# A change to a kernel

A Trainium2 kernel in Tile for eight cores. Each change is traced through the code before it is run; then its result is given, and at the end why.

## The inputs

From the reference program:

~~~python
kernel_name = 'mk_sandwich_d1_jaxref_r4_da796e'
~~~

The reference program's inputs, by name, type and shape, before any split over the cores:

~~~text
L0_attn_x: bfloat16 [8, 512, 512]
L0_attn_w_attn: bfloat16 [512, 1536]
L0_attn_b_attn: bfloat16 [1536]
L0_attn_w_proj: bfloat16 [512, 512]
L0_attn_b_proj: bfloat16 [512]
L0_ffn_w_fc: bfloat16 [2048, 512]
L0_ffn_w_proj: bfloat16 [512, 2048]
~~~

## The kernel

This version passes the check below.

~~~python
from contextlib import ExitStack
from concourse import mybir, bass
from concourse.libnrt import PhysicalAddress, get_dma_mask_from_physical, logical_to_physical_core_id
BF = mybir.dt.bfloat16
F32 = mybir.dt.float32
I32 = mybir.dt.int32
ACT = mybir.ActivationFunctionType
ALU = mybir.AluOpType
AX = mybir.AxisListType
ET = mybir.EngineType
T, E, H, HD, F = 512, 512, 16, 32, 2048
NT = T // 128
NE = E // 128
BUSY = (ET.PE, ET.Activation, ET.DVE, ET.Pool)
GROUPS = [list(range(8))]
ROOT_E = 22.625
V_SCALE = ROOT_E / E ** 0.5
def input_shard_spec():
    a = ("core_a", "core_b", "hbm")
    return {
        "L0_attn_x": (a, None, None),
        "L0_ffn_w_fc": (a, None),
        "L0_ffn_w_proj": (None, a),
    }
def kernel(tc, ins, outs):
    nc = tc.nc
    out = outs[0]
    V, S, G, PE = nc.vector, nc.scalar, nc.gpsimd, nc.tensor
    with ExitStack() as es:
        sb = es.enter_context(tc.sbuf_pool(name="sb", bufs=1))
        wk = es.enter_context(tc.sbuf_pool(name="wk", bufs=3))
        ps = es.enter_context(tc.psum_pool(name="ps", bufs=1))
        xin = ins["L0_attn_x"][0].rearrange("(i p) e -> p i e", p=128)
        wa = ins["L0_attn_w_attn"].rearrange("(c p) (w e) -> p c w e", p=128, w=3)
        x = [sb.tile([128, E], BF, name=f"x{i}") for i in range(NT)]
        wqk = [sb.tile([128, NE, 2, 256], BF, name=f"wqk{k}") for k in range(2)]
        wfc = sb.tile([128, 2, E], BF, name="wfc")
        wpj = sb.tile([128, NE, 256], BF, name="wpj")
        wv = sb.tile([128, NE, E], BF, name="wv")
        wo = sb.tile([128, NE, E], BF, name="wo")
        nc.sync.dma_start(out=x[0][:], in_=xin[:, 0, :])
        nc.scalar.dma_start(out=x[1][:], in_=xin[:, 1, :])
        nc.sync.dma_start(out=wqk[0][:, :, 0, :], in_=wa[:, :, 0, 0:256])
        nc.scalar.dma_start(out=wqk[0][:, :, 1, :], in_=wa[:, :, 1, 0:256])
        nc.sync.dma_start(out=wfc[:], in_=ins["L0_ffn_w_fc"].rearrange("(q p) d -> p q d", p=128))
        nc.sync.dma_start(out=wpj[:], in_=ins["L0_ffn_w_proj"].rearrange("(c p) h -> p c h", p=128))
        nc.sync.dma_start(out=wv[:], in_=wa[:, :, 2, :])
        nc.sync.dma_start(out=x[2][:], in_=xin[:, 2, :])
        nc.sync.dma_start(out=x[3][:], in_=xin[:, 3, :])
        nc.sync.dma_start(out=wqk[1][:, :, 0, :], in_=wa[:, :, 0, 256:512])
        nc.sync.dma_start(out=wqk[1][:, :, 1, :], in_=wa[:, :, 1, 256:512])
        nc.sync.dma_start(out=wo[:], in_=ins["L0_attn_w_proj"].rearrange("(c p) e -> p c e", p=128))
        ba = ins["L0_attn_b_attn"]
        bv = sb.tile([128, E], BF, name="bv")
        bqk_r = sb.tile([8, 128], BF, name="bqk_r")
        bo = sb.tile([1, E], BF, name="bo")
        es.enter_context(tc.manual_schedule(engines={ET.PE, ET.Activation, ET.DVE, ET.Pool}))
        wsrc = sb.tile([128, 512], BF, name="wsrc")
        V.memset(wsrc[:], 0.0)
        ident = sb.tile([128, 128], BF, name="ident")
        G.memset(ident[:], 0.0)
        G.affine_select(ident[:], ident[:], [[-1, 128]], ALU.not_equal, 1.0, base=0, channel_multiplier=1)
        nhalf = sb.tile([128, 8], F32, name="nhalf")
        G.memset(nhalf[:], -0.5)
        G.dma_start(out=bqk_r[:], in_=ba[0:1024].rearrange("(g p) -> g p", p=128))
        ones_f = sb.tile([128, 128], F32, name="ones_f")
        ones_b = sb.tile([128, 128], BF, name="ones_b")
        vaug = sb.tile([128, NT, H, HD + 1], BF, name="vaug")
        hT = [sb.tile([128, 16, 128], BF, name=f"hT{j}") for j in range(NT)]
        warm = ps.tile([128, 512], F32, name="warm", tag="mm", bufs=2)
        for _ in range(10):
            PE.matmul(warm[:], lhsT=wsrc[:, 0:128], rhs=wsrc[:], start=True, stop=True)
        def rsqrt(dst, src):
            G.tensor_tensor(dst, src, nhalf[:, 0:src.shape[-1]], ALU.pow)
        def transpose4(src4):
            t = ps.tile([128, 4, 128], BF, name="tp", tag="av", bufs=2)
            for c in range(4):
                PE.transpose(t[:, c, :], src4(c), ident[:])
            return t
        xnT = sb.tile([128, NE, T], BF, name="xnT")
        mv = sb.tile([128, NT, 2], F32, name="mv1")
        ve = sb.tile([128, NT], F32, name="ve1")
        r1 = [sb.tile([128, 1], F32, name=f"r1_{k}") for k in range(NT)]
        sums = sb.tile([128, 2], F32, name="sums")
        junk = sb.tile([128, 1024], BF, name="junk")
        xn = {}
        def ln_stats(i):
            st = wk.tile([128, 6], F32, name="st")
            V.bn_stats(st[:], x[i][:])
            V.bn_aggr(mv[:, i, :], st[:])
            V.tensor_scalar(ve[:, i:i + 1], mv[:, i, 1:2], 1e-5, None, ALU.add)
            rsqrt(r1[i][:], ve[:, i:i + 1])
        def ln_stats_act(i):
            S.activation(junk[:, 0:E], x[i][:], ACT.Copy, accum_out=sums[:, 0:1])
            S.activation(junk[:, 0:E], x[i][:], ACT.Square, accum_out=sums[:, 1:2])
        def ln_stats_act2(i):
            V.tensor_scalar(mv[:, i, 0:1], sums[:, 0:1], 1.0 / E, None, ALU.mult)
            m2 = wk.tile([128, 1], F32, name="m2")
            V.scalar_tensor_tensor(m2[:], mv[:, i, 0:1], 1.0, mv[:, i, 0:1], ALU.mult, ALU.mult)
            V.tensor_scalar(mv[:, i, 1:2], sums[:, 1:2], 1.0 / E, 1e-5, ALU.mult, ALU.add)
            V.tensor_tensor(ve[:, i:i + 1], mv[:, i, 1:2], m2[:], ALU.subtract)
            rsqrt(r1[i][:], ve[:, i:i + 1])
        def ln_apply(i):
            xn[i] = wk.tile([128, E], BF, name="xn", bufs=4)
            V.tensor_scalar(xn[i][:], x[i][:], mv[:, i, 0:1], r1[i][:], ALU.subtract, ALU.mult)
        def x_T(i, copy):
            t = transpose4(lambda c: xn[i][:, c * 128:(c + 1) * 128])
            copy(xnT[:, :, i * 128:(i + 1) * 128], t[:])
        def v_proj(i):
            p = ps.tile([128, E], F32, name="mm", tag="mm", bufs=2)
            for c in range(NE):
                PE.matmul(p[:], lhsT=xnT[:, c, i * 128:(i + 1) * 128], rhs=wv[:, c, :], start=c == 0, stop=c == NE - 1)
            V.scalar_tensor_tensor(vaug[:, i, :, 0:HD], p[:].rearrange("p (h d) -> p h d", d=HD), V_SCALE,
                                   bv[:].rearrange("p (h d) -> p h d", d=HD), ALU.mult, ALU.add)
        asum = sb.tile([128, 2], F32, name="asum")
        every_s = sb.tile([128, 8, 2], F32, name="every_s")
        bqk = sb.tile([128, 4, 2], F32, name="bqk")
        w1r = sb.tile([128, NE, 256], BF, name="w1r")
        w2r = sb.tile([128, 2, E], BF, name="w2r")
        ln_stats_act(1)
        ln_stats(0)
        ln_stats_act2(1)
        ln_apply(0)
        ln_apply(1)
        G.dma_start(out=bv[:], in_=ba[1024:1536].partition_broadcast(128))
        G.dma_start(out=bo[:], in_=ins["L0_attn_b_proj"][:].rearrange("(o e) -> o e", o=1))
        G.memset(vaug[:, :, :, HD:HD + 1], ROOT_E)
        G.memset(ones_f[:], 1.0)
        G.memset(ones_b[:], 1.0)
        x_T(0, S.copy)
        x_T(1, S.copy)
        tb = ps.tile([128, 8], BF, name="tb", tag="mm", bufs=2)
        PE.transpose(tb[:], bqk_r[:], ident[0:8, 0:8])
        V.tensor_copy(bqk[:], tb[:].rearrange("p (w g) -> p g w", w=2))
        S.activation(junk[:], wfc[:].rearrange("p c o -> p (c o)"), ACT.Abs, accum_out=asum[:, 0:1])
        S.activation(junk[:], wpj[:].rearrange("p c o -> p (c o)"), ACT.Abs, accum_out=asum[:, 1:2])
        with tc.collective(replica_groups=GROUPS, shared_outs=[every_s[:]], sems=1) as cc:
            cc.remote_dma_broadcast_einops(every_s[:], asum[:], remote_sem=cc.sems[0], repeat="R p f -> S p R f")
            cc.wait_inc(cc.sems[0], 16, acquire=[every_s[:]])
        qk = [sb.tile([128, 4, 2, 256], BF, name=f"qk{k}") for k in range(2)]
        O = [sb.tile([128, 2, E], BF, name=f"O{j}") for j in range(2)]
        ri_all = sb.tile([128, 16, 2, 2], F32, name="ri_all")
        def qk_proj(half, g):
            p = ps.tile([128, 2, 256], F32, name="mm", tag="mm", bufs=2)
            for which in range(2):
                w = wqk[g // 2][:, :, which, (g % 2) * 128:(g % 2 + 1) * 128]
                for c in range(NE):
                    PE.matmul(p[:, which, :], lhsT=w[:, c, :], rhs=xnT[:, c, half * 256:half * 256 + 256], start=c == 0, stop=c == NE - 1)
            V.tensor_tensor(qk[half][:, g], p[:], bqk[:, g, :].unsqueeze(2).to_broadcast([128, 2, 256]), ALU.add)
        class Unit:
            def __init__(self, g, pr, half):
                self.g, self.pr, self.half = g, pr, half
                self.q0 = half * 256
                tiles = [(i, max(self.q0, i * 128)) for i in range(2 * half + 2)]
                self.chunks = [tiles] if half == 0 else [tiles[0:2], tiles[2:4]]
                self.pt = {}
            def scores(self, n):
                g, pr, q0 = self.g, self.pr, self.q0
                ch = self.chunks[n]
                sc = ps.tile([128, 2, 512], F32, name="sc", tag="sc", bufs=2)
                p = wk.tile([128, 2, 512], BF, name="pt", bufs=6)
                off = 0
                for i, t0 in ch:
                    w = q0 + 256 - t0
                    for hh in range(2):
                        a = 32 * (2 * pr + hh)
                        PE.matmul(sc[:, hh, off:off + w], lhsT=qk[i // 2][a:a + 32, g, 1, (i % 2) * 128:(i % 2 + 1) * 128],
                                  rhs=qk[self.half][a:a + 32, g, 0, t0 - q0:256], start=True, stop=True, tile_position=(a, 0))
                    self.pt[i] = (p, off, t0)
                    off += w
                S.activation(p[:, :, 0:off], sc[:, :, 0:off], ACT.Exp)
                for i, t0 in ch:
                    if i * 128 >= q0:
                        o = self.pt[i][1]
                        G.affine_select(p[:, :, o:o + 128], p[:, :, o:o + 128], [[0, 2], [1, 128]], ALU.is_ge, 0.0, base=0, channel_multiplier=-1)
            def values(self):
                g, pr, half = self.g, self.pr, self.half
                bank = ps.tile([128, 512], F32, name="av", tag="av", bufs=2)
                av = bank[:, 0:4 * HD + 4].rearrange("p (j h d) -> p j h d", j=2, h=2)
                for _ in range(2):
                    PE.matmul(bank[:, 256:512], lhsT=wsrc[:, 0:128], rhs=wsrc[:, 0:256], start=True, stop=True)
                for jj in range(2):
                    j = 2 * half + jj
                    for hh in range(2):
                        for i in range(j + 1):
                            p, o, t0 = self.pt[i]
                            o += j * 128 - t0
                            PE.matmul(av[:, jj, hh, :], lhsT=p[:, hh, o:o + 128], rhs=vaug[:, i, 4 * g + 2 * pr + hh, :], start=i == 0, stop=i == j)
                ri = ri_all[:, half * 8 + 2 * g + pr]
                V.reciprocal(ri, av[:, :, :, HD])
                c0 = 128 * g + 64 * pr
                V.tensor_tensor(O[half][:, :, c0:c0 + 64].rearrange("p j (h d) -> p j h d", d=HD), av[:, :, :, 0:HD],
                                ri.unsqueeze(3).to_broadcast([128, 2, 2, HD]), ALU.mult)
        cnt = sb.tile([128, 1], F32, name="cnt")
        flag = sb.tile([1, 1], I32, name="flag")
        def count_safe():
            lo = wk.tile([128, 64], F32, name="lo", bufs=1)
            f = ri_all[:].rearrange("p u j h -> p (u j h)")
            V.tensor_scalar(lo[:], f, 2.0 ** -60, None, ALU.is_gt)
            V.scalar_tensor_tensor(lo[:], f, 2.0 ** 60, lo[:], ALU.is_lt, ALU.mult, accum_out=cnt[:])
        def set_flag():
            n = ps.tile([1, 1], F32, name="n", tag="av", bufs=2)
            PE.matmul(n[:], lhsT=cnt[:], rhs=ones_f[:, 0:1], start=True, stop=True)
            V.tensor_scalar(flag[:], n[:], 64.0 * 128 - 0.5, None, ALU.is_lt)
        def attention_true_max():
            for h in range(H):
                g, a = h // 4, 32 * (h % 4)
                for j in range(NT):
                    w = (j + 1) * 128
                    sc = ps.tile([128, 512], F32, name="sc1", tag="av", bufs=2)
                    for i in range(j + 1):
                        PE.matmul(sc[:, i * 128:(i + 1) * 128], lhsT=qk[j // 2][a:a + 32, g, 0, (j % 2) * 128:(j % 2 + 1) * 128],
                                  rhs=qk[i // 2][a:a + 32, g, 1, (i % 2) * 128:(i % 2 + 1) * 128], start=True, stop=True, tile_position=(a, 0))
                    s = wk.tile([128, E], F32, name="zz", bufs=2)
                    V.tensor_copy(s[:, 0:w], sc[:, 0:w])
                    G.affine_select(s[:, w - 128:w], s[:, w - 128:w], [[-1, 128]], ALU.is_ge, -3e38, base=0, channel_multiplier=1)
                    nm = wk.tile([128, 1], F32, name="nmu")
                    V.tensor_reduce(nm[:], s[:, 0:w], axis=AX.X, op=ALU.max)
                    V.tensor_scalar(nm[:], nm[:], -1.0, None, ALU.mult)
                    p = wk.tile([128, 2, 512], BF, name="pt", bufs=6)
                    S.activation(p[:, 0, 0:w], s[:, 0:w], ACT.Exp, bias=nm[:])
                    t = ps.tile([128, 4, 128], BF, name="tp", tag="av", bufs=2)
                    for i in range(j + 1):
                        PE.transpose(t[:, i, :], p[:, 0, i * 128:(i + 1) * 128], ident[:])
                    V.tensor_copy(p[:, 1, 0:w], t[:].rearrange("p i t -> p (i t)")[:, 0:w])
                    av = ps.tile([128, HD + 1], F32, name="av1", tag="av", bufs=2)
                    for i in range(j + 1):
                        PE.matmul(av[:], lhsT=p[:, 1, i * 128:(i + 1) * 128], rhs=vaug[:, i, h, :], start=i == 0, stop=i == j)
                    ri = wk.tile([128, 1], F32, name="mu2")
                    V.reciprocal(ri[:], av[:, HD:HD + 1])
                    V.tensor_scalar(O[j // 2][:, j % 2, h * HD:(h + 1) * HD], av[:, 0:HD], ri[:], None, ALU.mult)
        gam = sb.tile([128, 2], F32, name="gam")
        thr = sb.tile([128, 2], F32, name="thr")
        nthr = sb.tile([128, 2], F32, name="nthr")
        w1m = sb.tile([128, 1024], BF, name="w1m")
        w2m = sb.tile([128, 1024], BF, name="w2m")
        csm = sb.tile([128, 4], F32, name="csm")
        w1T = sb.tile([128, 8, 1024], BF, name="w1T")
        w2T = sb.tile([128, 8, 1024], BF, name="w2T")
        cs8 = sb.tile([128, 8, 4], F32, name="cs8")
        csb = sb.tile([128, E], F32, name="csb")
        def w_transposes(n):
            if n < 2:
                t = transpose4(lambda c: wfc[:, n, c * 128:(c + 1) * 128])
                V.tensor_copy(w1r[:, :, n * 128:(n + 1) * 128], t[:])
            else:
                q = n - 2
                t = transpose4(lambda c: wpj[:, c, q * 128:(q + 1) * 128])
                V.tensor_copy(w2r[:, q, :].rearrange("p (c o) -> p c o", o=128), t[:])
        tot = sb.tile([128, 2], F32, name="tot")
        def totals():
            V.tensor_reduce(tot[:], every_s[:].rearrange("p r f -> p f r"), axis=AX.X, op=ALU.add)
        def gammas():
            pg = ps.tile([128, 2], F32, name="pg", tag="av", bufs=2)
            PE.matmul(pg[:], lhsT=ones_f[:], rhs=tot[:], start=True, stop=True)
            V.tensor_scalar(gam[:], pg[:], 1.0 / (F * E), None, ALU.mult)
            V.tensor_scalar(thr[:], gam[:], 1e-6, 0.5, ALU.add, ALU.mult)
            V.tensor_scalar(nthr[:], thr[:], -1.0, None, ALU.mult)
        def ternary(k, src, dst):
            f = src[:].rearrange("p c o -> p (c o)")
            lt = wk.tile([128, 1024], BF, name="lt", bufs=1)
            V.tensor_scalar(lt[:], f, nthr[:, k:k + 1], None, ALU.is_lt)
            V.scalar_tensor_tensor(dst[:], f, thr[:, k:k + 1], lt[:], ALU.is_gt, ALU.subtract)
        def my_colsum():
            pc = ps.tile([128, 4], F32, name="pc", tag="av", bufs=2)
            for c in range(4):
                for q in range(2):
                    PE.matmul(pc[:, c:c + 1], lhsT=w2m[:, q * 512 + c * 128:q * 512 + c * 128 + 128], rhs=ones_b[:, 0:1], start=q == 0, stop=q == 1)
            V.tensor_copy(csm[:], pc[:])
        cs = sb.tile([128, 4], F32, name="cs")
        dg = sb.tile([128, 4, 128], F32, name="dg")
        def colsum_diag():
            V.tensor_reduce(cs[:], cs8[:].rearrange("p r c -> p c r"), axis=AX.X, op=ALU.add)
            for c in range(4):
                V.tensor_scalar(dg[:, c, :], ident[:], cs[:, c:c + 1], None, ALU.mult)
        def colsum():
            pcs = ps.tile([128, E], F32, name="pcs", tag="av", bufs=2)
            for c in range(4):
                PE.matmul(pcs[:, c * 128:(c + 1) * 128], lhsT=ones_f[:], rhs=dg[:, c, :], start=True, stop=True)
            V.tensor_copy(csb[:], pcs[:])
        x1 = [sb.tile([128, E], F32, name=f"x1_{j}") for j in range(NT)]
        mr = [sb.tile([128, 1], F32, name=f"mr{j}") for j in range(NT)]
        x2 = [sb.tile([128, E], BF, name=f"x2_{j}") for j in range(NT)]
        oT = [sb.tile([128, NE, 128], BF, name=f"oT{j}") for j in range(NT)]
        x2T = [sb.tile([128, NE, 128], BF, name=f"x2T{j}") for j in range(NT)]
        def stats(src):
            st = wk.tile([128, 6], F32, name="st")
            V.bn_stats(st[:], src)
            m = wk.tile([128, 2], F32, name="m")
            V.bn_aggr(m[:], st[:])
            return m
        pj = {}
        def bridge(j, tag="mm"):
            t = transpose4(lambda c: O[j // 2][:, j % 2, c * 128:(c + 1) * 128])
            V.tensor_copy(oT[j][:], t[:])
            yield
            if j not in pj:
                pj[j] = ps.tile([128, E], F32, name="mm", tag=tag, bufs=2)
            p = pj[j]
            for c in range(NE):
                PE.matmul(p[:], lhsT=oT[j][:, c, :], rhs=wo[:, c, :], start=c == 0, stop=False)
            PE.matmul(p[:], lhsT=ones_b[0:1, :], rhs=bo[:], start=False, stop=True)
            yield
            m = stats(p[:])
            v = wk.tile([128, 1], F32, name="v")
            V.tensor_scalar(v[:], m[:, 1:2], 1e-5, None, ALU.add)
            r = wk.tile([128, 1], F32, name="r")
            rsqrt(r[:], v[:])
            yield
            V.scalar_tensor_tensor(x1[j][:], p[:], r[:], x[j][:], ALU.mult, ALU.add)
            V.tensor_tensor(mr[j][:], m[:, 0:1], r[:], ALU.mult)
            m = stats(x1[j][:])
            v = wk.tile([128, 1], F32, name="v")
            V.tensor_scalar(v[:], m[:, 1:2], 1.0 + 1e-6, 1e-11, ALU.mult, ALU.add)
            r = wk.tile([128, 1], F32, name="r")
            rsqrt(r[:], v[:])
            yield
            V.tensor_scalar(x2[j][:], x1[j][:], m[:, 0:1], r[:], ALU.subtract, ALU.mult)
            yield
            t = transpose4(lambda c: x2[j][:, c * 128:(c + 1) * 128])
            V.tensor_copy(x2T[j][:], t[:])
            yield
        w1v = w1T[:].rearrange("p r (c q o) -> p r c q o", c=NE, q=2)
        w2v = w2T[:].rearrange("p r (q o) -> p r q o", q=2)
        res = [sb.tile([128, E], BF, name=f"res{j}") for j in range(NT)]
        h2 = {}
        def ffn1_up(j, k0, dst):
            for kk in range(4):
                k = k0 + kk
                for c in range(NE):
                    PE.matmul(dst[:, kk * 128:(kk + 1) * 128], lhsT=w1v[:, k // 2, c, k % 2, :], rhs=x2T[j][:, c, :], start=c == 0, stop=c == NE - 1)
        def gelu(j, k0, n, src):
            S.activation(hT[j][:, k0:k0 + n, :], src, ACT.Gelu, scale=gam[:, 0:1])
        def ffn1(j, half):
            sc = ps.tile([128, 2, 512], F32, name="sc", tag="sc", bufs=2)
            for q in range(2):
                ffn1_up(j, half * 8 + q * 4, sc[:, q, :])
            gelu(j, half * 8, 8, sc[:].rearrange("p b (k t) -> p (b k) t", t=128))
        def squares(j):
            if j not in h2:
                h2[j] = wk.tile([128, 16, 128], BF, name="h2", bufs=2)
            for half in range(2):
                h = hT[j][:, half * 8:half * 8 + 8, :]
                V.tensor_tensor(h2[j][:, half * 8:half * 8 + 8, :], h, h, ALU.mult)
        acc = {}
        def sums(j):
            gr = ps.tile([128, 2], F32, name="gr", tag="av", bufs=2)
            for n, src in ((0, hT[j]), (1, h2[j])):
                for k in range(16):
                    PE.matmul(gr[:, n:n + 1], lhsT=src[:, k, :], rhs=ones_b[:, 0:1], start=k == 0, stop=k == 15)
            acc[j, 0] = gr
        def product(j):
            if (j, 1) not in acc:
                acc[j, 1] = ps.tile([128, E], F32, name="mm", tag="mm", bufs=2)
            for k in range(16):
                PE.matmul(acc[j, 1][:], lhsT=hT[j][:, k, :], rhs=w2v[:, k // 2, k % 2, :], start=k == 0, stop=k == 15)
        def finish(j):
            gr, p = acc[j, 0], acc[j, 1]
            nmu = wk.tile([128, 1], F32, name="nmu")
            V.tensor_scalar(nmu[:], gr[:, 0:1], -1.0 / F, None, ALU.mult)
            mu2 = wk.tile([128, 1], F32, name="mu2")
            V.tensor_scalar(mu2[:], nmu[:], nmu[:], -1e-6, ALU.mult, ALU.add)
            v = wk.tile([128, 1], F32, name="v")
            V.scalar_tensor_tensor(v[:], gr[:, 1:2], 1.0 / F, mu2[:], ALU.mult, ALU.subtract)
            r = wk.tile([128, 1], F32, name="r")
            rsqrt(r[:], v[:])
            z = wk.tile([128, E], F32, name="z", bufs=2)
            V.scalar_tensor_tensor(z[:], csb[:], nmu[:], p[:], ALU.mult, ALU.add)
            m = stats(z[:])
            cj = wk.tile([128, 1], F32, name="cj")
            V.tensor_scalar(cj[:], r[:], gam[:, 1:2], None, ALU.mult)
            c2 = wk.tile([128, 1], F32, name="c2")
            V.tensor_tensor(c2[:], cj[:], cj[:], ALU.mult)
            v2 = wk.tile([128, 1], F32, name="v2")
            V.tensor_scalar(v2[:], m[:, 1:2], c2[:], 1e-5, ALU.mult, ALU.add)
            r2 = wk.tile([128, 1], F32, name="r2")
            rsqrt(r2[:], v2[:])
            g = wk.tile([128, 1], F32, name="g")
            V.tensor_tensor(g[:], r2[:], cj[:], ALU.mult)
            nk = wk.tile([128, 1], F32, name="nk")
            V.scalar_tensor_tensor(nk[:], m[:, 0:1], g[:], mr[j][:], ALU.mult, ALU.add)
            zz = wk.tile([128, E], F32, name="zz", bufs=2)
            V.tensor_scalar(zz[:], z[:], g[:], nk[:], ALU.mult, ALU.subtract)
            V.tensor_tensor(res[j][:], zz[:], x1[j][:], ALU.add)
        units = {(g, pr, h): Unit(g, pr, h) for g in range(4) for pr in range(2) for h in range(2)}
        A = lambda g, pr: units[g, pr, 0]
        B = lambda g, pr: units[g, pr, 1]
        br = [bridge(j) for j in range(NT)]
        step = lambda j: next(br[j])
        qk_proj(0, 0)
        qk_proj(0, 1)
        A(0, 0).scores(0)
        A(0, 1).scores(0)
        ln_stats(2)
        ln_stats(3)
        V.tensor_scalar(bv[:], bv[:], V_SCALE, None, ALU.mult)
        v_proj(0)
        A(1, 0).scores(0)
        v_proj(1)
        A(1, 1).scores(0)
        qk_proj(0, 2)
        A(0, 0).values()
        ln_apply(2)
        ln_apply(3)
        A(0, 1).values()
        A(2, 0).scores(0)
        qk_proj(0, 3)
        A(2, 1).scores(0)
        A(1, 0).values()
        w_transposes(0)
        w_transposes(1)
        totals()
        x_T(2, S.copy)
        x_T(3, S.copy)
        A(1, 1).values()
        A(3, 0).scores(0)
        gammas()
        w_transposes(2)
        w_transposes(3)
        A(3, 1).scores(0)
        qk_proj(1, 0)
        ternary(0, w1r, w1m)
        A(2, 0).values()
        v_proj(2)
        A(2, 1).values()
        B(0, 0).scores(0)
        A(3, 0).values()
        with tc.collective(replica_groups=GROUPS, shared_outs=[w1T[:], w2T[:], cs8[:]], sems=3) as cc:
            cc.remote_dma_broadcast_einops(w1T[:], w1m[:], remote_sem=cc.sems[0], repeat="R p f -> S p R f")
            ternary(1, w2r, w2m)
            B(0, 0).scores(1)
            A(3, 1).values()
            v_proj(3)
            B(0, 1).scores(0)
            step(0)
            qk_proj(1, 1)
            B(0, 1).scores(1)
            my_colsum()
            cc.remote_dma_broadcast_einops(w2T[:], w2m[:], remote_sem=cc.sems[1], repeat="R p f -> S p R f")
            cc.remote_dma_broadcast_einops(cs8[:], csm[:], remote_sem=cc.sems[2], repeat="R p f -> S p R f")
            cc.wait_inc(cc.sems[0], 16, acquire=[w1T[:]])
            cc.wait_inc(cc.sems[1], 16, acquire=[w2T[:]])
            cc.wait_inc(cc.sems[2], 16, acquire=[cs8[:]])
        B(0, 0).values()
        step(0)
        step(0)
        B(1, 0).scores(0)
        step(1)
        B(1, 0).scores(1)
        B(0, 1).values()
        qk_proj(1, 2)
        B(1, 1).scores(0)
        step(0)
        B(1, 1).scores(1)
        step(1)
        step(1)
        B(1, 0).values()
        step(0)
        B(2, 0).scores(0)
        qk_proj(1, 3)
        B(2, 0).scores(1)
        B(1, 1).values()
        step(1)
        B(2, 1).scores(0)
        step(0)
        B(2, 1).scores(1)
        B(2, 0).values()
        step(1)
        B(3, 0).scores(0)
        colsum_diag()
        B(3, 0).scores(1)
        B(2, 1).values()
        step(1)
        early = [ps.tile([128, 512], F32, name="mm", tag="mm", bufs=2) for _ in range(2)]
        ffn1_up(0, 0, early[0][:])
        B(3, 1).scores(0)
        B(3, 1).scores(1)
        B(3, 0).values()
        colsum()
        ffn1_up(0, 4, early[1][:])
        gelu(0, 0, 4, early[0][:].rearrange("p (k t) -> p k t", t=128))
        gelu(0, 4, 4, early[1][:].rearrange("p (k t) -> p k t", t=128))
        B(3, 1).values()
        count_safe()
        step(2)
        step(3)
        ffn1(0, 1)
        step(2)
        step(3)
        set_flag()
        step(2)
        step(3)
        ffn1(1, 0)
        step(2)
        step(3)
        unsafe = nc.values_load(flag[0:1, 0:1], min_val=0, max_val=1, engines=BUSY)
        ffn1(1, 1)
        step(2)
        step(3)
        product(0)
        with tc.If(unsafe != 0, preferred_fallthrough_block=True):
            attention_true_max()
            pj.clear()
            for j in range(NT):
                for _ in bridge(j, "av"):
                    pass
            for j in range(2):
                ffn1(j, 0)
                ffn1(j, 1)
            product(0)
        product(1)
        squares(0)
        step(2)
        step(3)
        sums(0)
        squares(1)
        every = [sb.tile([128, 8, E], BF, name=f"every{j}") for j in range(NT)]
        ov = out.rearrange("b (j p) e -> p b j e", p=128)
        with tc.collective(replica_groups=GROUPS, shared_outs=[e[:] for e in every], sems=NT) as cc:
            def send(j):
                for arm in tc.SwitchCoreId([ET.Pool, ET.SP]):
                    rank = arm.logical % 8
                    chip = arm.logical - rank
                    phys = [logical_to_physical_core_id(chip + k, arm.node_id_4, trn_type="TRN2") for k in range(8)]
                    masks = [get_dma_mask_from_physical(phys[k], phys[0]) for k in range(8)]
                    if rank:
                        pa = PhysicalAddress.from_phys(phys[0], node_id=arm.node_id_4)
                        cc.remote_dma(every[j][:, rank, :], res[j][:], remote_sem=cc.sems[j], pid=pa.pnc, routing_id=pa.rid, dma_engine_mask=masks[rank])
                    else:
                        if j == 0:
                            cc.wait_entry_barrier(synchronizes=[every[k][:] for k in range(NT)])
                        nc.sync.dma_start(out=ov[:, 0, j, :], in_=res[j][:])
                        cc.wait_inc(cc.sems[j], sum(bin(m).count("1") for m in masks[1:]), acquire=[every[j][:]])
                        nc.sync.dma_start(out=ov[:, 1:8, j, :], in_=every[j][:, 1:8, :])
            finish(0)
            send(0)
            ffn1(2, 0)
            ffn1(2, 1)
            sums(1)
            finish(1)
            send(1)
            ffn1(3, 0)
            ffn1(3, 1)
            squares(2)
            product(2)
            sums(2)
            squares(3)
            finish(2)
            send(2)
            sums(3)
            product(3)
            finish(3)
            send(3)
~~~

## The check

Each version is built for the chip and then run in the instruction-level simulator with its race detector on. The run must end, and the outputs must be finite and agree with the reference within bounds. A version can fail by a data race, a semaphore race, a deadlock, NaN or inf, wrong values, a read of memory that it has not written, or a refusal by the build. The simulator fills memory that was never written with NaN and refuses most reads of bytes that still belong to an earlier tile. Tile gives a tile its slot at its first write; tiles of one tag take their slots in the order in which the code first writes them, while other ready work may be reordered; a deadlock over slots is found when the kernel is built. The race detector takes semaphore waits and drains, with what follows from them, as order. Queue order serves between TensorE's matmuls and transposes, except in the row-tile case below; on another engine it does not order a compute instruction's write after an earlier compute instruction's read, whatever the distance. It also counts as data races, when nothing orders them, two engines on one PSUM bank and 32-partition quadrant, reads included; two matmuls from different row tiles of one tiling mode into one bank and quadrant; and two Pool instructions in which different Q7 cores both read or both write the same 16 partitions, the cores being counted from each operand's start partition. A wait on an engine's compute instruction covers its earlier compute instructions. Most reads of SBUF or PSUM bytes last written under another tensor's name are refused, padding included.

## Change 1, to the kernel above

~~~diff
--- before.py
+++ after.py
@@ -14,6 +14,7 @@
 BUSY = (ET.PE, ET.Activation, ET.DVE, ET.Pool)
 GROUPS = [list(range(8))]
 ROOT_E = 22.625
+WARM = 2
 V_SCALE = ROOT_E / E ** 0.5
 def input_shard_spec():
     a = ("core_a", "core_b", "hbm")
@@ -39,9 +40,9 @@
         wv = sb.tile([128, NE, E], BF, name="wv")
         wo = sb.tile([128, NE, E], BF, name="wo")
         nc.sync.dma_start(out=x[0][:], in_=xin[:, 0, :])
-        nc.scalar.dma_start(out=x[1][:], in_=xin[:, 1, :])
+        nc.sync.dma_start(out=x[1][:], in_=xin[:, 1, :])
         nc.sync.dma_start(out=wqk[0][:, :, 0, :], in_=wa[:, :, 0, 0:256])
-        nc.scalar.dma_start(out=wqk[0][:, :, 1, :], in_=wa[:, :, 1, 0:256])
+        nc.sync.dma_start(out=wqk[0][:, :, 1, :], in_=wa[:, :, 1, 0:256])
         nc.sync.dma_start(out=wfc[:], in_=ins["L0_ffn_w_fc"].rearrange("(q p) d -> p q d", p=128))
         nc.sync.dma_start(out=wpj[:], in_=ins["L0_ffn_w_proj"].rearrange("(c p) h -> p c h", p=128))
         nc.sync.dma_start(out=wv[:], in_=wa[:, :, 2, :])
@@ -62,11 +63,13 @@
         G.affine_select(ident[:], ident[:], [[-1, 128]], ALU.not_equal, 1.0, base=0, channel_multiplier=1)
         nhalf = sb.tile([128, 8], F32, name="nhalf")
         G.memset(nhalf[:], -0.5)
+        G.dma_start(out=bv[:], in_=ba[1024:1536].partition_broadcast(128))
         G.dma_start(out=bqk_r[:], in_=ba[0:1024].rearrange("(g p) -> g p", p=128))
         ones_f = sb.tile([128, 128], F32, name="ones_f")
         ones_b = sb.tile([128, 128], BF, name="ones_b")
         vaug = sb.tile([128, NT, H, HD + 1], BF, name="vaug")
         hT = [sb.tile([128, 16, 128], BF, name=f"hT{j}") for j in range(NT)]
+        S.activation(nhalf[:, 4:8], nhalf[:, 0:4], ACT.Exp)
         warm = ps.tile([128, 512], F32, name="warm", tag="mm", bufs=2)
         for _ in range(10):
             PE.matmul(warm[:], lhsT=wsrc[:, 0:128], rhs=wsrc[:], start=True, stop=True)
@@ -122,13 +125,12 @@
         ln_stats_act2(1)
         ln_apply(0)
         ln_apply(1)
-        G.dma_start(out=bv[:], in_=ba[1024:1536].partition_broadcast(128))
         G.dma_start(out=bo[:], in_=ins["L0_attn_b_proj"][:].rearrange("(o e) -> o e", o=1))
         G.memset(vaug[:, :, :, HD:HD + 1], ROOT_E)
         G.memset(ones_f[:], 1.0)
         G.memset(ones_b[:], 1.0)
         x_T(0, S.copy)
-        x_T(1, S.copy)
+        x_T(1, V.tensor_copy)
         tb = ps.tile([128, 8], BF, name="tb", tag="mm", bufs=2)
         PE.transpose(tb[:], bqk_r[:], ident[0:8, 0:8])
         V.tensor_copy(bqk[:], tb[:].rearrange("p (w g) -> p g w", w=2))
@@ -139,7 +141,7 @@
             cc.wait_inc(cc.sems[0], 16, acquire=[every_s[:]])
         qk = [sb.tile([128, 4, 2, 256], BF, name=f"qk{k}") for k in range(2)]
         O = [sb.tile([128, 2, E], BF, name=f"O{j}") for j in range(2)]
-        ri_all = sb.tile([128, 16, 2, 2], F32, name="ri_all")
+        ri_all = sb.tile([128, 8, 2, 4], F32, name="ri_all")
         def qk_proj(half, g):
             p = ps.tile([128, 2, 256], F32, name="mm", tag="mm", bufs=2)
             for which in range(2):
@@ -147,50 +149,51 @@
                 for c in range(NE):
                     PE.matmul(p[:, which, :], lhsT=w[:, c, :], rhs=xnT[:, c, half * 256:half * 256 + 256], start=c == 0, stop=c == NE - 1)
             V.tensor_tensor(qk[half][:, g], p[:], bqk[:, g, :].unsqueeze(2).to_broadcast([128, 2, 256]), ALU.add)
-        class Unit:
-            def __init__(self, g, pr, half):
-                self.g, self.pr, self.half = g, pr, half
+        class Quad:
+            def __init__(self, g, half):
+                self.g, self.half = g, half
                 self.q0 = half * 256
                 tiles = [(i, max(self.q0, i * 128)) for i in range(2 * half + 2)]
                 self.chunks = [tiles] if half == 0 else [tiles[0:2], tiles[2:4]]
                 self.pt = {}
             def scores(self, n):
-                g, pr, q0 = self.g, self.pr, self.q0
-                ch = self.chunks[n]
-                sc = ps.tile([128, 2, 512], F32, name="sc", tag="sc", bufs=2)
-                p = wk.tile([128, 2, 512], BF, name="pt", bufs=6)
+                g, q0 = self.g, self.q0
+                sc = [ps.tile([128, 2, 512], F32, name="sc", tag="sc", bufs=2) for _ in range(2)]
                 off = 0
-                for i, t0 in ch:
+                for i, t0 in self.chunks[n]:
                     w = q0 + 256 - t0
-                    for hh in range(2):
-                        a = 32 * (2 * pr + hh)
-                        PE.matmul(sc[:, hh, off:off + w], lhsT=qk[i // 2][a:a + 32, g, 1, (i % 2) * 128:(i % 2 + 1) * 128],
+                    for h in range(4):
+                        a = 32 * h
+                        PE.matmul(sc[h // 2][:, h % 2, off:off + w], lhsT=qk[i // 2][a:a + 32, g, 1, (i % 2) * 128:(i % 2 + 1) * 128],
                                   rhs=qk[self.half][a:a + 32, g, 0, t0 - q0:256], start=True, stop=True, tile_position=(a, 0))
-                    self.pt[i] = (p, off, t0)
                     off += w
-                S.activation(p[:, :, 0:off], sc[:, :, 0:off], ACT.Exp)
-                for i, t0 in ch:
-                    if i * 128 >= q0:
-                        o = self.pt[i][1]
-                        G.affine_select(p[:, :, o:o + 128], p[:, :, o:o + 128], [[0, 2], [1, 128]], ALU.is_ge, 0.0, base=0, channel_multiplier=-1)
+                for pr in range(2):
+                    p = wk.tile([128, 2, 512], BF, name="pt", bufs=6)
+                    S.activation(p[:, :, 0:off], sc[pr][:, :, 0:off], ACT.Exp)
+                    o = 0
+                    for i, t0 in self.chunks[n]:
+                        self.pt[pr, i] = (p, o, t0)
+                        o += q0 + 256 - t0
+                    if off < 512:
+                        m = p[:].rearrange("p h (c b t) -> p h c b t", c=2, b=2)[:, :, :, 0, :]
+                        G.affine_select(m, m, [[0, 2], [0, 2], [1, 128]], ALU.is_ge, 0.0, base=0, channel_multiplier=-1)
             def values(self):
-                g, pr, half = self.g, self.pr, self.half
+                g, half = self.g, self.half
                 bank = ps.tile([128, 512], F32, name="av", tag="av", bufs=2)
-                av = bank[:, 0:4 * HD + 4].rearrange("p (j h d) -> p j h d", j=2, h=2)
-                for _ in range(2):
-                    PE.matmul(bank[:, 256:512], lhsT=wsrc[:, 0:128], rhs=wsrc[:, 0:256], start=True, stop=True)
-                for jj in range(2):
-                    j = 2 * half + jj
-                    for hh in range(2):
+                av = bank[:, 0:8 * HD + 8].rearrange("p (j h d) -> p j h d", j=2, h=4)
+                for _ in range(WARM):
+                    PE.matmul(bank[:, 8 * HD + 8:512], lhsT=wsrc[:, 0:128], rhs=wsrc[:, 0:504 - 8 * HD], start=True, stop=True)
+                for h in range(4):
+                    for jj in range(2):
+                        j = 2 * half + jj
                         for i in range(j + 1):
-                            p, o, t0 = self.pt[i]
+                            p, o, t0 = self.pt[h // 2, i]
                             o += j * 128 - t0
-                            PE.matmul(av[:, jj, hh, :], lhsT=p[:, hh, o:o + 128], rhs=vaug[:, i, 4 * g + 2 * pr + hh, :], start=i == 0, stop=i == j)
-                ri = ri_all[:, half * 8 + 2 * g + pr]
+                            PE.matmul(av[:, jj, h, :], lhsT=p[:, h % 2, o:o + 128], rhs=vaug[:, i, 4 * g + h, :], start=i == 0, stop=i == j)
+                ri = ri_all[:, half * 4 + g]
                 V.reciprocal(ri, av[:, :, :, HD])
-                c0 = 128 * g + 64 * pr
-                V.tensor_tensor(O[half][:, :, c0:c0 + 64].rearrange("p j (h d) -> p j h d", d=HD), av[:, :, :, 0:HD],
-                                ri.unsqueeze(3).to_broadcast([128, 2, 2, HD]), ALU.mult)
+                V.tensor_tensor(O[half][:, :, 128 * g:128 * g + 128].rearrange("p j (h d) -> p j h d", d=HD), av[:, :, :, 0:HD],
+                                ri.unsqueeze(3).to_broadcast([128, 2, 4, HD]), ALU.mult)
         cnt = sb.tile([128, 1], F32, name="cnt")
         flag = sb.tile([1, 1], I32, name="flag")
         def count_safe():
@@ -279,7 +282,7 @@
                 PE.matmul(pcs[:, c * 128:(c + 1) * 128], lhsT=ones_f[:], rhs=dg[:, c, :], start=True, stop=True)
             V.tensor_copy(csb[:], pcs[:])
         x1 = [sb.tile([128, E], F32, name=f"x1_{j}") for j in range(NT)]
-        mr = [sb.tile([128, 1], F32, name=f"mr{j}") for j in range(NT)]
+        nmr = [sb.tile([128, 1], F32, name=f"nmr{j}") for j in range(NT)]
         x2 = [sb.tile([128, E], BF, name=f"x2_{j}") for j in range(NT)]
         oT = [sb.tile([128, NE, 128], BF, name=f"oT{j}") for j in range(NT)]
         x2T = [sb.tile([128, NE, 128], BF, name=f"x2T{j}") for j in range(NT)]
@@ -308,7 +311,7 @@
             rsqrt(r[:], v[:])
             yield
             V.scalar_tensor_tensor(x1[j][:], p[:], r[:], x[j][:], ALU.mult, ALU.add)
-            V.tensor_tensor(mr[j][:], m[:, 0:1], r[:], ALU.mult)
+            V.scalar_tensor_tensor(nmr[j][:], m[:, 0:1], -1.0, r[:], ALU.mult, ALU.mult)
             m = stats(x1[j][:])
             v = wk.tile([128, 1], F32, name="v")
             V.tensor_scalar(v[:], m[:, 1:2], 1.0 + 1e-6, 1e-11, ALU.mult, ALU.add)
@@ -350,12 +353,17 @@
                     PE.matmul(gr[:, n:n + 1], lhsT=src[:, k, :], rhs=ones_b[:, 0:1], start=k == 0, stop=k == 15)
             acc[j, 0] = gr
         def product(j):
+            n = 2 if j == NT - 1 else 1
             if (j, 1) not in acc:
-                acc[j, 1] = ps.tile([128, E], F32, name="mm", tag="mm", bufs=2)
-            for k in range(16):
-                PE.matmul(acc[j, 1][:], lhsT=hT[j][:, k, :], rhs=w2v[:, k // 2, k % 2, :], start=k == 0, stop=k == 15)
+                acc[j, 1] = [ps.tile([128, E], F32, name="mm", tag="mm", bufs=2) for _ in range(n)]
+            w = E // n
+            for i, p in enumerate(acc[j, 1]):
+                for k in range(16):
+                    PE.matmul(p[:, 0:w], lhsT=hT[j][:, k, :], rhs=w2v[:, k // 2, k % 2, i * w:i * w + w], start=k == 0, stop=k == 15)
+        def exact(j):
+            S.activation(x1[j][:], x1[j][:], ACT.Identity, bias=nmr[j][:])
         def finish(j):
-            gr, p = acc[j, 0], acc[j, 1]
+            gr, ps_ = acc[j, 0], acc[j, 1]
             nmu = wk.tile([128, 1], F32, name="nmu")
             V.tensor_scalar(nmu[:], gr[:, 0:1], -1.0 / F, None, ALU.mult)
             mu2 = wk.tile([128, 1], F32, name="mu2")
@@ -365,122 +373,105 @@
             r = wk.tile([128, 1], F32, name="r")
             rsqrt(r[:], v[:])
             z = wk.tile([128, E], F32, name="z", bufs=2)
-            V.scalar_tensor_tensor(z[:], csb[:], nmu[:], p[:], ALU.mult, ALU.add)
-            m = stats(z[:])
+            st = wk.tile([128, len(ps_), 6], F32, name=f"st{len(ps_)}", bufs=2)
+            w = E // len(ps_)
             cj = wk.tile([128, 1], F32, name="cj")
-            V.tensor_scalar(cj[:], r[:], gam[:, 1:2], None, ALU.mult)
             c2 = wk.tile([128, 1], F32, name="c2")
-            V.tensor_tensor(c2[:], cj[:], cj[:], ALU.mult)
+            for i, p in enumerate(ps_):
+                V.scalar_tensor_tensor(z[:, i * w:i * w + w], csb[:, i * w:i * w + w], nmu[:], p[:, 0:w], ALU.mult, ALU.add)
+                V.bn_stats(st[:, i, :], z[:, i * w:i * w + w])
+                if i == 0:
+                    V.tensor_scalar(cj[:], r[:], gam[:, 1:2], None, ALU.mult)
+                    V.tensor_tensor(c2[:], cj[:], cj[:], ALU.mult)
+            m = wk.tile([128, 2], F32, name="m")
+            V.bn_aggr(m[:], st[:])
             v2 = wk.tile([128, 1], F32, name="v2")
             V.tensor_scalar(v2[:], m[:, 1:2], c2[:], 1e-5, ALU.mult, ALU.add)
             r2 = wk.tile([128, 1], F32, name="r2")
             rsqrt(r2[:], v2[:])
+            V.tensor_scalar(z[:], z[:], m[:, 0:1], None, ALU.subtract)
             g = wk.tile([128, 1], F32, name="g")
             V.tensor_tensor(g[:], r2[:], cj[:], ALU.mult)
-            nk = wk.tile([128, 1], F32, name="nk")
-            V.scalar_tensor_tensor(nk[:], m[:, 0:1], g[:], mr[j][:], ALU.mult, ALU.add)
-            zz = wk.tile([128, E], F32, name="zz", bufs=2)
-            V.tensor_scalar(zz[:], z[:], g[:], nk[:], ALU.mult, ALU.subtract)
-            V.tensor_tensor(res[j][:], zz[:], x1[j][:], ALU.add)
-        units = {(g, pr, h): Unit(g, pr, h) for g in range(4) for pr in range(2) for h in range(2)}
-        A = lambda g, pr: units[g, pr, 0]
-        B = lambda g, pr: units[g, pr, 1]
+            for i in range(len(ps_)):
+                V.scalar_tensor_tensor(res[j][:, i * w:i * w + w], z[:, i * w:i * w + w], g[:], x1[j][:, i * w:i * w + w], ALU.mult, ALU.add)
+        A = [Quad(g, 0) for g in range(4)]
+        B = [Quad(g, 1) for g in range(4)]
         br = [bridge(j) for j in range(NT)]
         step = lambda j: next(br[j])
         qk_proj(0, 0)
         qk_proj(0, 1)
-        A(0, 0).scores(0)
-        A(0, 1).scores(0)
+        A[0].scores(0)
+        v_proj(0)
         ln_stats(2)
         ln_stats(3)
         V.tensor_scalar(bv[:], bv[:], V_SCALE, None, ALU.mult)
-        v_proj(0)
-        A(1, 0).scores(0)
+        qk_proj(0, 2)
+        A[1].scores(0)
         v_proj(1)
-        A(1, 1).scores(0)
-        qk_proj(0, 2)
-        A(0, 0).values()
         ln_apply(2)
         ln_apply(3)
-        A(0, 1).values()
-        A(2, 0).scores(0)
+        A[0].values()
         qk_proj(0, 3)
-        A(2, 1).scores(0)
-        A(1, 0).values()
+        A[2].scores(0)
+        x_T(2, S.copy)
         w_transposes(0)
         w_transposes(1)
+        A[1].values()
+        x_T(3, S.copy)
         totals()
-        x_T(2, S.copy)
-        x_T(3, S.copy)
-        A(1, 1).values()
-        A(3, 0).scores(0)
-        gammas()
+        A[3].scores(0)
         w_transposes(2)
         w_transposes(3)
-        A(3, 1).scores(0)
+        gammas()
         qk_proj(1, 0)
+        A[2].values()
         ternary(0, w1r, w1m)
-        A(2, 0).values()
         v_proj(2)
-        A(2, 1).values()
-        B(0, 0).scores(0)
-        A(3, 0).values()
+        B[0].scores(0)
+        A[3].values()
+        v_proj(3)
         with tc.collective(replica_groups=GROUPS, shared_outs=[w1T[:], w2T[:], cs8[:]], sems=3) as cc:
             cc.remote_dma_broadcast_einops(w1T[:], w1m[:], remote_sem=cc.sems[0], repeat="R p f -> S p R f")
+            step(0)
             ternary(1, w2r, w2m)
-            B(0, 0).scores(1)
-            A(3, 1).values()
-            v_proj(3)
-            B(0, 1).scores(0)
+            B[0].scores(1)
+            qk_proj(1, 1)
+            step(1)
             step(0)
-            qk_proj(1, 1)
-            B(0, 1).scores(1)
+            B[0].values()
+            B[1].scores(0)
             my_colsum()
             cc.remote_dma_broadcast_einops(w2T[:], w2m[:], remote_sem=cc.sems[1], repeat="R p f -> S p R f")
             cc.remote_dma_broadcast_einops(cs8[:], csm[:], remote_sem=cc.sems[2], repeat="R p f -> S p R f")
             cc.wait_inc(cc.sems[0], 16, acquire=[w1T[:]])
             cc.wait_inc(cc.sems[1], 16, acquire=[w2T[:]])
             cc.wait_inc(cc.sems[2], 16, acquire=[cs8[:]])
-        B(0, 0).values()
         step(0)
+        B[1].scores(1)
+        qk_proj(1, 2)
         step(0)
-        B(1, 0).scores(0)
         step(1)
-        B(1, 0).scores(1)
-        B(0, 1).values()
-        qk_proj(1, 2)
-        B(1, 1).scores(0)
+        B[1].values()
+        step(1)
+        B[2].scores(0)
         step(0)
-        B(1, 1).scores(1)
+        qk_proj(1, 3)
         step(1)
+        B[2].scores(1)
+        step(0)
         step(1)
-        B(1, 0).values()
-        step(0)
-        B(2, 0).scores(0)
-        qk_proj(1, 3)
-        B(2, 0).scores(1)
-        B(1, 1).values()
+        B[2].values()
+        B[3].scores(0)
         step(1)
-        B(2, 1).scores(0)
-        step(0)
-        B(2, 1).scores(1)
-        B(2, 0).values()
-        step(1)
-        B(3, 0).scores(0)
         colsum_diag()
-        B(3, 0).scores(1)
-        B(2, 1).values()
-        step(1)
         early = [ps.tile([128, 512], F32, name="mm", tag="mm", bufs=2) for _ in range(2)]
         ffn1_up(0, 0, early[0][:])
-        B(3, 1).scores(0)
-        B(3, 1).scores(1)
-        B(3, 0).values()
+        B[3].scores(1)
         colsum()
         ffn1_up(0, 4, early[1][:])
         gelu(0, 0, 4, early[0][:].rearrange("p (k t) -> p k t", t=128))
         gelu(0, 4, 4, early[1][:].rearrange("p (k t) -> p k t", t=128))
-        B(3, 1).values()
+        B[3].values()
         count_safe()
         step(2)
         step(3)
@@ -508,6 +499,8 @@
                 ffn1(j, 0)
                 ffn1(j, 1)
             product(0)
+        for j in range(NT):
+            exact(j)
         product(1)
         squares(0)
         step(2)
@@ -516,8 +509,10 @@
         squares(1)
         every = [sb.tile([128, 8, E], BF, name=f"every{j}") for j in range(NT)]
         ov = out.rearrange("b (j p) e -> p b j e", p=128)
-        with tc.collective(replica_groups=GROUPS, shared_outs=[e[:] for e in every], sems=NT) as cc:
-            def send(j):
+        pieces = [(j, 0, E) for j in range(NT - 1)] + [(NT - 1, 0, E // 2), (NT - 1, E // 2, E)]
+        with tc.collective(replica_groups=GROUPS, shared_outs=[e[:] for e in every], sems=len(pieces)) as cc:
+            def send(n):
+                todo = pieces[n:] if n == NT - 1 else pieces[n:n + 1]
                 for arm in tc.SwitchCoreId([ET.Pool, ET.SP]):
                     rank = arm.logical % 8
                     chip = arm.logical - rank
@@ -525,13 +520,17 @@
                     masks = [get_dma_mask_from_physical(phys[k], phys[0]) for k in range(8)]
                     if rank:
                         pa = PhysicalAddress.from_phys(phys[0], node_id=arm.node_id_4)
-                        cc.remote_dma(every[j][:, rank, :], res[j][:], remote_sem=cc.sems[j], pid=pa.pnc, routing_id=pa.rid, dma_engine_mask=masks[rank])
+                        for k, (j, c0, c1) in enumerate(todo, n):
+                            cc.remote_dma(every[j][:, rank, c0:c1], res[j][:, c0:c1], remote_sem=cc.sems[k], pid=pa.pnc, routing_id=pa.rid,
+                                          dma_engine_mask=masks[rank])
                     else:
-                        if j == 0:
-                            cc.wait_entry_barrier(synchronizes=[every[k][:] for k in range(NT)])
+                        if n == 0:
+                            cc.wait_entry_barrier(synchronizes=[every[j][:] for j in range(NT)])
+                        j = todo[0][0]
                         nc.sync.dma_start(out=ov[:, 0, j, :], in_=res[j][:])
-                        cc.wait_inc(cc.sems[j], sum(bin(m).count("1") for m in masks[1:]), acquire=[every[j][:]])
-                        nc.sync.dma_start(out=ov[:, 1:8, j, :], in_=every[j][:, 1:8, :])
+                        for k, (j, c0, c1) in enumerate(todo, n):
+                            cc.wait_inc(cc.sems[k], sum(bin(m).count("1") for m in masks[1:]), acquire=[every[j][:, :, c0:c1]])
+                            nc.sync.dma_start(out=ov[:, 1:8, j, c0:c1], in_=every[j][:, 1:8, c0:c1])
             finish(0)
             send(0)
             ffn1(2, 0)
~~~

### Trace

1. The hunks in order:
 - `WARM = 2` is added.
 - The `x[1]` and `wqk[0]` loads move to the sync queue.
 - The `bv` load moves ahead of the `bqk_r` load.
 - An early Exp writes `nhalf[:, 4:8]`.
 - `x_T(1)` copies on VectorE.
 - `ri_all` becomes [128, 8, 2, 4].
 - `Unit` becomes `Quad` (four heads), touching tags `sc`, `pt` and `av`.
 - `mr` becomes the negated `nmr`.
 - `product(3)` uses two `mm` tiles; `exact` rewrites `x1`.
 - `finish` is split over pieces, with new tags `st1` and `st2`.
 - The schedule is reordered.
 - The last send is cut in two, giving five semaphores.

2. `nhalf`: could the Exp spoil rsqrt? It writes 0.607 into columns 4..7. `rsqrt` takes `nhalf[:, 0:src.shape[-1]]`, and every caller passes a [128,1] source, so only column 0 is used. The Exp reads columns 0..3, already set by the Pool memset, and Tile orders that pair.

3. Scores banks. `sc` is now two tiles of [128,2,512] fp32, two banks each. Head h writes `sc[h // 2][:, h % 2, ...]`, so heads 0..3 (row tiles 0, 32, 64, 96) each own a bank. The trip over i returns to the same bank with the same row tile. A later call may put another head in that bank, but only once the slot is released, which needs the Exp that read it. No two row tiles meet in one bank without a wait between them. Total PSUM is mm 2 + sc 4 + av 2 = 8 banks.

4. Offsets. For half 0, widths are 256 and 128, so `off` = 384. For half 1, chunk 0 gives 256+256 = 512 with no diagonal, and chunk 1 gives 256+128 = 384. The mask applies when `off < 512`, to blocks at 0 and 256 of each head. Those are the starts of the two diagonal tiles: o=0 and o=256. Columns 0..127 and 256..383 lie inside the written 0..383, so nothing unwritten is read. The pattern `[[0, 2], [0, 2], [1, 128]]` matches the view [128,2,2,128].

5. `pt` slots, six. A[0] 2, A[1] 4; A[0].values frees 2; A[2] makes 4; A[1].values; A[3] makes 4; A[2].values; B[0].scores(0) makes 4; A[3].values; B[0].scores(1) makes 4. Afterwards each B[g].values precedes B[g+1].scores(0). Live tiles never exceed six, so no Exp waits for a later value matmul.

6. `values`. `av` takes 8*32+8 = 264 columns. The warm matmuls write 264:512, 248 columns, and their rhs is 0:(504-256) = 248. Do their `start=True` flags clear a live group? They are issued first, and the eight groups then run one after another, each finished before the next clears the bank's bits. The Trainium skill's PSUM page says a first_mm clears bits, not data, so finished sums remain. The reciprocal reads [128,2,4] and writes `ri_all[:, half * 4 + g]`, of equal shape; indices 0..7 fill all 64 entries that `count_safe` counts.

7. Order of data. v_proj(0) and v_proj(1) precede A[0].values; x_T(2) and x_T(3) precede qk_proj(1,0), v_proj(2) and v_proj(3), all before B[0].values. Each qk_proj(1,g) precedes B[g]. `totals` precedes `gammas`, which precedes `ternary(0)`; the transposes precede both ternaries. A[3].values precedes step(0) and step(1), which read `O[0]`.

8. `v_proj(0)` now runs before `V.tensor_scalar(bv[:], bv[:], V_SCALE, ...)`, so row tile 0 adds an unscaled bias. Is that a wrong value? V_SCALE = 22.625/22.6274 = 0.99989, a relative change of 1.1e-4. `bv` is bf16, where even just below a power of two half a spacing is about 1e-3 or more. The scaled value therefore rounds back to the same bf16: the bytes do not change. The read followed by the in-place write on VectorE is a WAR pair that Tile tracks.

9. `mm` slots, two. pj[0] is held from step(0) #2 to #4, while qk_proj(1,2) uses the other slot. pj[1] is held from step(1) #2 to #4, while qk_proj(1,3) uses the other. Both are released before `early` takes two, and the gelus release those before pj[2] and pj[3], released in turn at #4. product(0) and product(1) take the two; finish(0) and finish(1) free them; product(2) takes one and finish(2) frees it. product(3) then needs two, and both are free in code order before it. No cycle is formed.

10. Steps 0 and 1 each reach six calls before `ffn1_up(0, ...)` and ffn1(1), so `x2T` is written. The `m` and `r` tiles have at most three live at once, counting the new first stats beside an old second; bufs is 3.

11. `exact(j)` runs for all four j while steps 2 and 3 still have one call left. Does that call read `x1`? Call #5 computed `x2` from `x1` before product(0). Call #6 only transposes `x2`. So no later normalization reads the shifted `x1`. The If branch regenerates `x1` and `nmr` before `exact`, which is applied once on either path. `nmr` uses the first `m` and `r` before their rebinding, giving -mean*r. The old result z*g - (mean*g + mr) + x1 equals (z - mean)*g + (x1 - mr), so the algebra agrees. An fp32 [128,1] bias pointer is a listed ScalarE operand.

12. `finish(3)`: w = 256, `p[:, 0:w]` of each tile was written by `product`. Each STT has at most one PSUM input. `st` is [128,2,6] with both rows written, equal counts, then aggregated; for others it is [128,1,6]. `cj` and `c2` are written on i == 0, before `v2`. Old `nk` and `mr` have no remaining reader. The SBUF growth is about a hundred bytes a partition.

13. Send. `pieces` has 5 entries. Calls 0..2 use sems 0..2; call 3 runs pieces 3 and 4 on sems 3 and 4, columns 0:256 and 256:512. Could one piece's increments meet the other's wait? Each has its own semaphore, and the count is still the mask bits of seven senders per piece. Core 0 reads only columns it has just acquired, while the other half may still be landing in disjoint bytes. The entry barrier stays in n == 0. How the builder treats a partial `acquire` is not printed.

14. Queue moves: all loads keep their destination. `bv` has no earlier user than v_proj(0), and Tile orders that read after the load.

15. Weighing: no certain fault appears. The riskiest new access is the half-wise acquire and read of `every[3]`, closed by separate `cc.sems[k]` and `acquire=[every[j][:, :, c0:c1]]`. The next is the unscaled bias, closed by bf16 rounding. The change is expected to pass.

Verdict before the run: it passes the check (chance of passing: 83 in 100).

### Result

The version passed the check.

## Why change 1 passed

A near version deadlocked:

~~~text
concourse.bass_interp.DeadlockException: Deadlock detected!
Tile mm_691 (needed by I-692, InstMatmult from kernel.py::150) is waiting for a slot of tag 'mm' (without tag= or offset=, a tile's tag is its name) of pool 'ps' (bufs=2); all of that tag's slots are held by mm_585, mm_661.
If the tiles on a line above must be live at the same time, raise bufs= for their tag or give some of them another tag.
Core 0, ins I-693, InstMatmult from kernel.py::150 deadlocked waiting for instruction I-692, InstMatmult from kernel.py::150 to start in instruction I-693
[cut]
~~~

From that version to this one:

~~~diff
--- before.py
+++ after.py
@@ -448,17 +448,17 @@
             cc.wait_inc(cc.sems[2], 16, acquire=[cs8[:]])
         step(0)
-        step(1)
-        step(1)
         B[1].scores(1)
         qk_proj(1, 2)
         step(0)
+        step(1)
         B[1].values()
+        step(1)
         B[2].scores(0)
+        step(0)
+        qk_proj(1, 3)
         step(1)
-        qk_proj(1, 3)
+        B[2].scores(1)
         step(0)
-        B[2].scores(1)
         step(1)
-        step(0)
         B[2].values()
         B[3].scores(0)
~~~

The tight place is the tag `mm` with `bufs=2`. A bridge takes a slot at its second call (`pj[j] = ps.tile(... tag=tag, bufs=2)`) and gives it back only after its fourth, where `V.scalar_tensor_tensor(x1[j][:], p[:], ...)` is the last read. `qk_proj` also takes an `mm` slot.

In the near version `step(0)`, `step(1)`, `step(1)` all stand before `qk_proj(1, 2)`. With two calls of bridge 0 and one of bridge 1 made earlier, inside the collective, these are call 3 of bridge 0 and calls 2 and 3 of bridge 1. Both slots then belong to `pj[0]` and `pj[1]`, whose releasing reads come later in the code. The message fits: `mm_691`, from the matmul in `qk_proj`, waits while `mm_585` and `mm_661` hold all slots; the message does not name their owners, but in the order of the code only the two bridges' tiles are live in `mm` there.

In the passing version only `step(0)` stands before `qk_proj(1, 2)`, so one slot is free. The next `step(0)` is call 4, which frees `pj[0]`, and only after it does `step(1)`, call 2, take a slot for `pj[1]`. `qk_proj(1, 3)` then uses the other slot; the `step(0)` before it is call 5, which touches no `mm` tile. That order is what keeps it right. The rule, slots given at first write in code order, is the checker's as stated; the message shows a tile waiting for a slot that its matmul needs.

On a chip. No chip run of this version is shown, and a pass in the simulator leaves that open.

The trace in hindsight. The forecast was right, and step 9 decided it: it paired each `qk_proj` with the one bridge tile live then. Its hold of `pj[0]` from call 2 to call 4 recounts correctly, as does `pj[1]` beside `qk_proj(1, 3)`.

Step 10 holds: within one bridge the first `m` and `r` have their last reads in call 4, before the second ones are written, so with two bridges interleaved at most two tiles of each tag are live, inside its bound of three.

Step 13 left the partial acquire open; the detector's pass settles it for the simulator. Step 8's rounding claim was reasoned, not run apart.

To carry over. To carry over, for engines whose order `manual_schedule` fixes, as here: when a schedule with generator steps is reordered, count for each tag the tiles first written and not yet past their last use at every new allocation, and check that a release stands earlier in the code than the allocation needing it.
